# A change to a kernel

A Trainium2 kernel in raw Bass for eight cores. Each change is traced through the code before it is run; then its result is given, and at the end why.

## The inputs

From the reference program:

~~~python
kernel_name = 'mk_xattn_ffn_d2_seqx_r8_2bdd24'
~~~

The reference program's inputs, by name, type and shape, before any split over the cores:

~~~text
x: float32 [4, 256, 256]
ctx_1024: float32 [4, 256, 128]
mask_BxS2_bf1: bool [4, 256]
L0_xattn_Wq: float32 [256, 2048]
L0_xattn_Wk: float32 [128, 1024]
L0_xattn_Wv: float32 [128, 1024]
L0_xattn_Wo: float32 [2048, 256]
L0_ffn_gate_w: float32 [8, 256]
L0_ffn_w_gate: float32 [8, 256, 176]
L0_ffn_w_up: float32 [8, 256, 176]
L0_ffn_w_down: float32 [8, 176, 256]
L0_ffn_shgate_w: float32 [256]
L0_ffn_shw_gate: float32 [256, 352]
L0_ffn_shw_up: float32 [256, 352]
L0_ffn_shw_down: float32 [352, 256]
L1_xattn_in_proj_w: float32 [256, 128]
L1_xattn_conv_w: float32 [256, 1, 4]
L1_xattn_conv_b: float32 [256]
L1_xattn_x_proj_w: float32 [40, 256]
L1_xattn_dt_proj_w: float32 [256, 8]
L1_xattn_dt_proj_b: float32 [256]
L1_xattn_A_log: float32 [256, 16]
L1_xattn_D: float32 [256]
L1_ffn_gate_w: float32 [256, 768]
L1_ffn_up_w: float32 [256, 768]
L1_ffn_down_w: float32 [768, 256]
L1_ffn_gate_scale: float32 [768]
L1_ffn_up_scale: float32 [768]
L1_ffn_down_scale: float32 [256]
~~~

## The kernel

This version passes the check below. Parts that the changes do not touch are left out, as marked.

~~~python
from contextlib import ExitStack
import concourse.bass as bass
from concourse import mybir
F32 = mybir.dt.float32
BF16 = mybir.dt.bfloat16
U8 = mybir.dt.uint8
I32 = mybir.dt.int32
ALU = mybir.AluOpType
ACT = mybir.ActivationFunctionType
AX = mybir.AxisListType
P = 128
CORES = 8
B, T, D = 4, 256, 256
C = 128
HEADS, G = 16, 8
DB = D // P
ST = T // P
TB = T // P
OWN, OTHER = 0, 1
# ... lines 20 to 29 left out
ROUND = 768
ROUNDS = 3 * PART1 // ROUND
NS, RANK, TAPS = 16, 8, 4
XP = RANK + 2 * NS
ET = 2
PAIRS = NS // 2
# ... lines 36 to 40 left out
         -0.13674769705383674, 0.07836166801762622, -0.02958850739253811, 0.005253457797007794]
SMALL = [
    ("ident", P), ("in_w", ET * P), ("conv_w", ET * TAPS), ("conv_b", ET), ("xp_w", ET * XP), ("dt_w", ET * P), ("dt_b", ET),
    ("a_log", ET * NS), ("d_skip", ET), ("past_flag", 1), ("xp_scale", 1),
    ("g_scale", J1), ("u_scale", J1), ("route_w", DB * 10), ("lower", E * E),
]
EARLY = 4
SMALL_AT = {}
SMALL_COLS = 0
for _name, _n in SMALL:
# ... lines 51 to 60 stand in the diff
ITEMS = [(OTHER, k) for k in CHUNK_ORDER] + [(OWN, k) for k in CHUNK_ORDER]
# ... lines 62 to 69 stand in the diff
def build_program(nc, x, ctx_t, ctx_seq, wkv, wq, wo, ffn0, ffn1, small, mask, down_scale, bc_rows, out):
    stack = ExitStack()
    with stack:
        def sb(name, shape, dt=F32):
            return stack.enter_context(nc.sbuf_tensor(name, shape, dt))
        def sem(name):
            return stack.enter_context(nc.semaphore(name))
        sm = sb("sm", [P, SMALL_COLS])
        xs = sb("xs", [P, TB, D])
        ctx = sb("ctx", [P, T])
        seq = sb("seq", [P, T])
        wq_sb = sb("wq_sb", [P, 2, DB, HEADS // 2 * P])
        wo_sb = sb("wo_sb", [P, HEADS, D])
        w0 = [sb(f"w0_{k}", [P, FFN0_COLS]) for k in range(CHUNKS)]
        wkv_sb = w0[CHUNK_ORDER[-1]][:, 0:2 * G * P]
        raw1 = [sb(f"raw1_{n}", [P, PART1])[:, :] for n in ("gate", "up", "down")]
        mask_sb = sb("mask_sb", [P, T], U8)
# ... lines 87 to 92 left out
        ot = sb("ot", [P, G, 2, T])
        s_min = sb("s_min", [P, HEADS * TB])
        s_sum = sb("s_sum", [P, HEADS * TB])
        s_inv = sb("s_inv", [P, HEADS * TB])
        kt = sb("kt", [P, G, T])
        vv = sb("vv", [P, ST, G * P])
        pt = sb("pt", [P, 2, ST, 2, T])
        qt = sb("qt", [P, 2, 2, T])
        xn = sb("xn", [P, TB, D])
        bn = sb("bn", [P, TB, 6])
        mv = sb("mv", [P, TB, 2])
        rstd = sb("rstd", [P, TB])
        neg_half = sb("neg_half", [P, TB])
# ... lines 106 to 111 stand in the diff
        da = sb("da", [P, 2, 2, ET, T])
        ring = sb("ring", [P, 2, 2, ET, T])
        ypair = sb("ypair", [P, 2, ET, P])
        ys = sb("ys", [P, ET, P])
        yz = sb("yz", [P, ET, P])
        xp_rows = sb("xp_rows", [XP, T])
        b_rows = sb("b_rows", [P, BC_TURNS * BC, T])
        c_rows = sb("c_rows", [P, BC_TURNS * BC, P])
        acoef = sb("acoef", [P, ET, NS])
        dhalf = sb("dhalf", [P, ET])
        lg = sb("lg", [P, 10])
        ex = sb("ex", [P, TB, 10])
        gt, eq = sb("gt", [P, E, E]), sb("eq", [P, E, E])
        rk = sb("rk", [P, E])
        r1 = sb("r1", [P, 1])
        cm = sb("cm", [P, TB, 10])
        gcoef, ucoef = sb("gcoef", [P, J1]), sb("ucoef", [P, J1])
        largest = sb("largest", [P, 2, ROUNDS])
        nan_flag = sb("nan_flag", [P, 1])
# ... lines 131 to 137 stand in the diff
        x_parts = [qt_flat[:, D + i * P:D + (i + 1) * P].bitcast(BF16).rearrange("p (d t) -> p d t", d=DB) for i in range(3)]
        ring_flat = ring[:, :, :, :, :].rearrange("p a n e l -> p (a n e l)")
        hid1 = ring_flat[:, 0:HID1].rearrange("p (j n) -> p j n", j=J1)
        round16 = [raw1[k].bitcast(BF16) for k in range(2)]
        bank = [stack.enter_context(nc.psum_tensor(f"bank{i}", [P, 512], F32)) for i in range(8)]
        sums = [bank[1], bank[0]]
        misc = bank[1]
        tile1 = lambda n, j, count=1: bank[2 + 2 * (j // 2) + n][:, j % 2 * P:(j % 2 + count) * P]
        kt_fill = lambda i: kt[:, 2 * i:2 * i + 2, :].rearrange("p g t -> p (g t)")
        vv_fill = lambda i: vv[:, (i - 4) // 2, (i - 4) % 2 * 512:((i - 4) % 2 + 1) * 512]
        def small_(name):
            a, b = SMALL_AT[name]
            return sm[:, a:b]
# ... lines 151 to 159 stand in the diff
        bc_in = [sem(f"bc_in{i}") for i in range(NS // BC)]
        a_chain, v_chain, g_chain = sem("a_chain"), sem("v_chain"), sem("g_chain")
        inv_ready = sem("inv_ready")
        mv_ready, rstd_ready, xn_ready, xt_filled, xt_ready = (
            sem(n) for n in ("mv_ready", "rstd_ready", "xn_ready", "xt_filled", "xt_ready"))
        in_filled, conv_done, pre_tanh, pre_u, xp_filled, xp_ready, dt_filled, dt_read, pre_e, dt_ready, a_exp, coef_ready = (
            sem(n) for n in ("in_filled", "conv_done", "pre_tanh", "pre_u", "xp_filled", "xp_ready", "dt_filled",
                             "dt_read", "pre_e", "dt_ready", "a_exp", "coef_ready"))
        da_zero, da_ready, dbu_ready, scanned, times_c, y_init, y_added, y_done, yz_ready, yt_filled = (
            sem(n) for n in ("da_zero", "da_ready", "dbu_ready", "scanned", "times_c", "y_init", "y_added", "y_done", "yz_ready", "yt_filled"))
        fill_done, fill_copied, mbias_ready, many_ready = (sem(n) for n in ("fill_done", "fill_copied", "mbias_ready", "many_ready"))
        q_filled, q_ready = sem("q_filled"), sem("q_ready")
        s_filled, s_masked, p_exp, p_norm, t_filled, pt_ready, v_filled, ot_ready = (
            sem(n) for n in ("s_filled", "s_masked", "p_exp", "p_norm", "t_filled", "pt_ready", "v_filled", "ot_ready"))
        o_summed = [sem("o_summed_own"), sem("o_summed_other")]
        half_ready, xs_kept, y_times_z = sem("half_ready"), sem("xs_kept"), sem("y_times_z")
        lg_filled, lg_copied, eq_ready, lg_ready, lg_exp, shared_exp, pad_zero = (
            sem(n) for n in ("lg_filled", "lg_copied", "eq_ready", "lg_ready", "lg_exp", "shared_exp", "pad_zero"))
        g_filled, u_filled, h_tanh, cm_ready, h_ready, ht_filled, ht_ready, d_done = (
            sem(n) for n in ("g_filled", "u_filled", "h_tanh", "cm_ready", "h_ready", "ht_filled", "ht_ready", "d_done"))
        nan_ready = sem("nan_ready")
        z_tanh, round_step, q1_ready, x_middle, x_low, down_by_row, down_by_column = (
            sem(n) for n in ("z_tanh", "round_step", "q1_ready", "x_middle", "x_low", "down_by_row", "down_by_column"))
        g1_filled, u1_filled, h1_tanh, h1_ready, d1_done, out_ready = (
            sem(n) for n in ("g1_filled", "u1_filled", "h1_tanh", "h1_ready", "d1_done", "out_ready"))
        LN_ATT, LN_MOE_OTHER, LN_MOE_OWN, LN_Z_OTHER, LN_Z_OWN, LN_FP8 = range(6)
        XT_ATT, XT_OTHER, XT_OWN, XT_FP8 = range(4)
        side = lambda tb: 1 if tb == OTHER else 2
        BOTH = (OWN, OTHER)
        block = stack.enter_context(nc.Block())
        @block.sync
# ... lines 191 to 201 stand in the diff
                    sp.wait_ge(times_c, (k - BC_TURNS + 1) * BC // 2)
                sp.dma_start(b_rows[:, turn, :], bc_rows[n, :].unsqueeze(0).to_broadcast([P, BC, T])).then_inc(bc_in[k], 16)
                sp.dma_start(c_rows[:, turn, :], bc_rows[NS + k * BC:NS + (k + 1) * BC, T - P:T].unsqueeze(0)
                             .to_broadcast([P, BC, P])).then_inc(bc_in[k], 16)
            def w0_load(k):
# ... lines 207 to 227 stand in the diff
        @block.tensor
        def _(pe):
            mm, transpose = nc.tensor.matmul, nc.tensor.transpose
            def ln_transpose(n, target, blocks):
                pe.wait_ge(xn_ready, n + 1)
                for d in range(DB):
                    for i, tb in enumerate(blocks):
                        at = (d * len(blocks) + i) * P
                        last = transpose(target[:, at:at + P], xn[:, tb, d * P:(d + 1) * P], ident)
                last.then_inc(xt_filled, 1)
            def fill(i):
                b = bank[FILL_BANK[i]]
# ... lines 240 to 249 stand in the diff
            def keep_clock(n):
                for _ in range(n):
                    mm(bank[2][:, 0:P], half_ident[:, :], half_ident[:, :], start=True, stop=True)
            def dt_rows():
                pe.wait_ge(pre_u, ET)
                pe.wait_ge(small_in, 16)
                for e in range(ET):
                    last = mm(misc[0:XP, 0:T], xp_w[:, e * XP:(e + 1) * XP], uu[:, e, :], start=e == 0, stop=e == ET - 1)
                last.then_inc(xp_filled, 1)
            def dt_steps():
                pe.wait_ge(xp_ready, 1)
                for e in range(ET):
                    last = mm(misc[:, e * T:(e + 1) * T], dt_w[0:RANK, e * P:(e + 1) * P], xp_rows[0:RANK, :], start=True, stop=True)
# ... lines 263 to 269 stand in the diff
                    pe.wait_ge(q_ready, g)
                for h in range(2):
                    w = slice((2 * at + h) * P, (2 * at + h + 1) * P)
                    for d in range(DB):
                        last = mm(bank[2][:, h * T:(h + 1) * T], wq_sb[:, half, d, w], xnt[:, d, :], start=d == 0, stop=d == DB - 1)
                last.then_inc(q_filled, 1)
# ... lines 276 to 294 stand in the diff
                    for s in range(ST):
                        for tb in range(TB):
                            at = (s * TB + tb) * P
                            last = transpose(bank[5 + h][:, at:at + P], prob[:, g % PR, h, tb, s * P:(s + 1) * P], ident)
                    last.then_inc(t_filled, 1)
            def values(g):
                pe.wait_ge(pt_ready, 2 * (g + 1))
                if g:
                    pe.wait_ge(ot_ready, g)
                else:
                    pe.wait_ge(fill_copied, FILLS)
                for s in range(ST):
                    last = mm(bank[7][:, :], vv[:, s, g * P:(g + 1) * P], pt[:, g % 2, s, :, :].rearrange("p h t -> p (h t)"),
                              start=s == 0, stop=s == ST - 1)
                last.then_inc(v_filled, 1)
            def outputs(g, tb):
                pe.wait_ge(ot_ready, g + 1)
                if g == 0:
                    pe.wait_ge(wo_in, 16)
                    pe.wait_ge(dt_read, ET)
                for h in range(2):
                    last = mm(sums[tb][:, 0:D], ot[:, g, h, tb * P:(tb + 1) * P], wo_sb[:, 2 * g + h, :],
                              start=g == 0 and h == 0, stop=g == G - 1 and h == 1)
                last.then_inc(o_summed[tb], 1)
            pe.wait_ge(early_in, 16)
            pe.wait_ge(seq_in, 16)
# ... lines 321 to 348 stand in the diff
                    values(r - 2)
                if r == G:
                    outputs(LATE, OWN)
                if r == G + 1:
                    outputs(LATE + 2, OWN)
                if 1 <= r <= G:
                    prob_transposes(r - 1)
                if r >= 2:
                    outputs(r - 2, OTHER)
                    if r - 2 < LATE:
                        outputs(r - 2, OWN)
            def tokens_of(tb):
                ln_transpose(LN_MOE_OTHER if tb == OTHER else LN_MOE_OWN, bank[6 if tb == OTHER else 7], (tb,))
# ... lines 362 to 366 left out
            def gate_up(m):
# ... lines 368 to 371 left out
                for n, filled in enumerate((g_filled, u_filled)):
                    for d in range(DB):
                        at = (n * DB + d) * CH
                        last = mm(bank[2 + 2 * n + m % 2][:, 0:CH], xnt[:, d, tb * P:(tb + 1) * P], w0[k][:, at:at + CH],
                                  start=d == 0, stop=d == DB - 1)
                    last.then_inc(filled, 1)
            def hid_transposes(m):
# ... lines 379 to 383 left out
                for n in range(CB):
                    last = transpose(bank[6 + m % 2][:, n * P:(n + 1) * P], hid[:, m % HID, n * P:(n + 1) * P], ident)
# ... lines 386 to 396 left out
            for g in range(LATE + 3, G):
                outputs(g, OWN)
            tokens_of(OTHER)
            logits_of(OTHER)
# ... lines 401 to 419 left out
            mm(bank[0][:, 0:D], ident, xs[:, OWN, :], start=True, stop=False)
            for e in (OTHER, OWN):
                pe.wait_ge(yz_ready, 1 if e == OTHER else 2)
                last = mm(bank[0][:, e * P:(e + 1) * P], yz[:, e, :], half_ident[:, :], start=False, stop=e == OWN)
# ... lines 424 to 426 left out
            mm(bank[0][:, 0:D], ident, xs[:, OWN, :], start=True, stop=False)
            ln_transpose(LN_FP8, misc, (OWN,))
            keep_clock(WARM[2])
            pe.wait_ge(round_step, len(ROUND_STEPS))
            def hidden_part(pair, n, i):
                if i:
                    pe.wait_ge((x_middle, x_low)[i - 1], 1)
                for j in (2 * pair, 2 * pair + 1):
                    for d in range(DB):
                        at = 2 * d * ROUND + j * P
# ... lines 437 to 441 left out
            for pair in range(2):
                for n in range(2):
                    hidden_part(pair, n, 0)
            for pair in range(J1 // 2):
                for n in range(2):
                    for i in range(0 if pair == 2 else 1, 3):
                        hidden_part(pair, n, i)
            pe.wait_ge(down_by_row, 2)
            for j in range(J1):
                pe.wait_ge(h1_ready, j // 2 + 1)
                last = mm(bank[0][:, 0:D], hid1[:, j, :], raw1[2][:, j * D:(j + 1) * D], start=False, stop=j == J1 - 1)
            last.then_inc(d1_done, 1)
        @block.scalar
        def _(act):
            chain = [0]
            def link(ins):
                chain[0] += 1
                ins.then_inc(a_chain, 1)
                act.wait_ge(a_chain, chain[0])
            def copy(dst, src, scale=1.0):
                return nc.scalar.activation(dst, src, ACT.Copy, scale=scale)
# ... lines 463 to 468 stand in the diff
                if i < 4:
                    copy(kt_fill(i), bank[FILL_BANK[i]][:, :]).then_inc(fill_copied, 1)
                else:
                    if i == 4:
                        act.wait_ge(many_ready, 1)
                    copy(vv_fill(i), bank[FILL_BANK[i]][:, :], scale=mask_any[:, 0:1]).then_inc(fill_copied, 1)
            def q_copy(g):
                act.wait_ge(q_filled, g + 1)
                if g >= 2:
                    act.wait_ge(s_filled, 2 * (g - 1))
                copy(qt[:, g % 2, :, :].rearrange("p h t -> p (h t)"), bank[2][:, :]).then_inc(q_ready, 1)
            def softplus_parts():
# ... lines 481 to 484 left out
                nc.scalar.activation(dtt[:, :, :], th[:, :, :], ACT.Exp, scale=-1.0).then_inc(pre_e, 1)
# ... lines 486 to 491 left out
            def decay(p, i):
# ... lines 493 to 498 left out
                for e in range(ET):
                    nc.scalar.activation(da[:, p % 2, i, e, 1:T], dtt[:, e, 1:T], ACT.Exp, scale=acoef[:, e, v:v + 1]).then_inc(da_ready, 1)
            def prob_exp(g, h):
                act.wait_ge(s_masked, 2 * g + h + 1)
                for tb in range(TB):
                    i = (2 * g + h) * TB + tb
                    p = prob[:, g % PR, h, tb, :]
                    last = nc.scalar.activation(p, p, ACT.Exp, bias=s_min[:, i:i + 1], scale=-1.0, accum_out=s_sum[:, i:i + 1])
                last.then_inc(p_exp, 1)
            def pt_copy(g):
                for h in range(2):
                    act.wait_ge(t_filled, 2 * g + h + 1)
                    if g >= 2 and h == 0:
                        act.wait_ge(v_filled, g - 1)
                    copy(pt[:, g % 2, :, h, :], bank[5 + h][:, :].rearrange("p (s t) -> p s t", s=ST)).then_inc(pt_ready, 1)
# ... lines 514 to 533 stand in the diff
                    act.wait_ge(xp_filled, 1)
                    copy(xp_rows[:, :], misc[0:XP, 0:T], scale=small_("xp_scale")[0:XP, :]).then_inc(xp_ready, 1)
# ... lines 536 to 550 stand in the diff
                    ot_copy(r - 2)
                if pair is not None:
                    decay(pair, 1)
                if 1 <= r <= G:
                    pt_copy(r - 1)
            def tokens_copy(tb):
                act.wait_ge(xt_filled, (XT_OTHER if tb == OTHER else XT_OWN) + 1)
                copy(xnt[:, :, tb * P:(tb + 1) * P], bank[6 if tb == OTHER else 7][:, 0:D].rearrange("p (d t) -> p d t", d=DB)).then_inc(xt_ready, 1)
            def logits_exp(tb):
                act.wait_ge(lg_filled, side(tb))
                nc.scalar.activation(ex[:, tb, E:E + 1], sums[tb][:, E:E + 1], ACT.Exp, scale=-1.0).then_inc(shared_exp, 1)
            def gate_exp(tb):
                act.wait_ge(lg_ready, side(tb))
                nc.scalar.activation(ex[:, tb, 0:E], lg[:, 0:E], ACT.Exp).then_inc(lg_exp, 1)
            def hid_tanh(m):
# ... lines 566 to 570 left out
                nc.scalar.activation(hid[:, m % HID, 0:CH], bank[2 + m % 2][:, 0:CH], ACT.Tanh, scale=0.5).then_inc(h_tanh, 1)
            def hid_copy(m):
                act.wait_ge(ht_filled, m + 1)
                if m >= HT:
                    act.wait_ge(d_done, m - HT + 1)
                copy(hidt[:, m % HT, :, :].rearrange("p b t -> p (b t)"), bank[6 + m % 2][:, 0:CB * P]).then_inc(ht_ready, 1)
            def z_gate(tb, n):
                act.wait_ge(xn_ready, n + 1)
                nc.scalar.activation(yz[:, tb, :], xn[:, tb, 0:P], ACT.Tanh, scale=0.5).then_inc(z_tanh, 1)
            def scale_rows(half):
                act.wait_ge(down_by_column, half + 1)
                for j in range(half * J1 // 2, (half + 1) * J1 // 2):
                    w = raw1[2][:, j * D:(j + 1) * D]
                    last = nc.scalar.activation(w, w, ACT.Identity, scale=ucoef[:, j:j + 1])
# ... lines 585 to 595 stand in the diff
                if m == 1:
                    logits_exp(OWN)
                if m == 2:
                    gate_exp(OWN)
                if m in (5, 6):
                    scale_rows(m - 5)
                if m == Z_OTHER_AT_ITEM:
                    z_gate(OTHER, LN_Z_OTHER)
            z_gate(OWN, LN_Z_OWN)
            act.wait_ge(xt_filled, XT_FP8 + 1)
# ... lines 606 to 611 left out
        def _(dve):
# ... lines 613 to 618 left out
            def statistics(n, blocks, source=None):
# ... lines 620 to 626 left out
                v_.tensor_scalar(rstd[:, at].unsqueeze(2), mv[:, at, 1:2], EPS, None, ALU.add).then_inc(mv_ready, 1)
# ... lines 628 to 646 left out
            def coefficients():
                dve.wait_ge(a_exp, 1)
                v_.tensor_scalar(acoef[:, :, :], acoef[:, :, :], -1.0, None, ALU.mult)
                v_.tensor_scalar(gcoef[:, :], small_("g_scale"), -0.5, None, ALU.mult)
                v_.scalar_tensor_tensor(ucoef[:, :], small_("g_scale"), -0.5, small_("u_scale"), ALU.mult, ALU.mult)
                v_.tensor_scalar(half_ident[:, :], ident, 0.5, None, ALU.mult).then_inc(half_ready, 1)
                v_.tensor_scalar(dhalf[:, :], d_skip, 0.5, None, ALU.mult).then_inc(coef_ready, 1)
            def mask_parts():
                dve.wait_ge(mask_in, 16)
                v_.reduce_max(mask_any[:, :], mask_sb[:, :], AX.X).then_inc(many_ready, 1)
                v_.tensor_scalar(mask_bias[:, :], mask_sb[:, :], 1.0, MASKED, ALU.subtract, ALU.mult).then_inc(mbias_ready, 1)
# ... lines 658 to 671 left out
            def scan(p):
                chained = ring[:, p % 2, :, :, :].rearrange("p n e l -> p (n e l)")
                dve.wait_ge(da_ready, 2 * ET * (p + 1))
                dve.wait_ge(dbu_ready, p + 1)
                v_.tensor_tensor_scan(chained, da[:, p % 2, :, :, :].rearrange("p n e l -> p (n e l)"), chained, 0.0,
                                      ALU.mult, ALU.add).then_inc(scanned, 1)
            def multiply_c(p):
                dve.wait_ge(scanned, p + 1)
                own = ring[:, p % 2, :, :, T - P:T]
                at = 2 * p % (BC_TURNS * BC)
                v_.tensor_tensor(own if p else ypair[:, :, :, :], own, c_rows[:, at:at + 2, :].unsqueeze(2).to_broadcast([P, 2, ET, P]),
                                 ALU.mult).then_inc(times_c, 1)
            def sum_y():
                dve.wait_ge(y_init, ET)
                dve.wait_ge(y_added, PAIRS - 1)
                link(v_.tensor_tensor(ys[:, :, :], ys[:, :, :], ypair[:, 0, :, :], ALU.add))
                v_.tensor_tensor(ys[:, :, :], ys[:, :, :], ypair[:, 1, :, :], ALU.add).then_inc(y_done, 1)
            def mask_scores(g):
                if g == 0:
                    dve.wait_ge(mbias_ready, 1)
                for h in range(2):
# ... lines 693 to 695 left out
                    for tb in range(TB):
                        i = (2 * g + h) * TB + tb
                        last = v_.tensor_tensor_reduce(
                            out=prob[:, g % PR, h, tb, :], in0=bank[3 + h][:, tb * T:(tb + 1) * T], in1=mask_bias[:, :],
# ... lines 700 to 705 left out
            def rounding(i):
                n, step = ROUND_STEPS[i]
                k, at = divmod(n * ROUND, PART1)
                w = raw1[k][:, at:at + ROUND]
                if step == 0:
                    dve.wait_ge(ffn1_in[k], 16)
                if i:
                    dve.wait_ge(round_step, i)
                if step == 0:
                    last = v_.tensor_scalar(expo.bitcast(I32), w.bitcast(I32), 0x7F800000, None, ALU.bitwise_and)
                elif step == 1:
                    last = v_.tensor_scalar(expo, expo, 2.0 ** -6, ROUNDER, ALU.max, ALU.mult)
                elif step == 2:
                    last = v_.tensor_tensor_reduce(out=w, in0=w, in1=expo, scale=1.0, scalar=0.0, op0=ALU.add, op1=ALU.max,
                                                   accum_out=largest[:, 0, n:n + 1])
                else:
                    rounded = round16[k][:, 2 * at:2 * at + ROUND] if k < 2 else w
                    last = v_.tensor_tensor_reduce(out=rounded, in0=expo, in1=w, scale=1.0, scalar=0.0, op0=ALU.subtract, op1=ALU.max,
                                                   accum_out=largest[:, 1, n:n + 1])
                last.then_inc(round_step, 1)
            def overflow_flag():
                dve.wait_ge(round_step, len(ROUND_STEPS))
                both = largest[:, :, 0:2 * PART1 // ROUND]
                link(v_.tensor_scalar(both[:, 0, :], both[:, 0, :], 256.0 * ROUNDER, None, ALU.subtract))
                link(v_.tensor_tensor(both[:, 0, :], both[:, 0, :], both[:, 1, :], ALU.max))
                link(v_.reduce_max(nan_flag[:, :], both[:, 0, :], AX.X))
                v_.tensor_scalar(nan_flag[:, :], nan_flag[:, :], 7.3e35, 0.0, ALU.mult, ALU.mult).then_inc(nan_ready, 1)
            def heads_sum(tb, n):
                dve.wait_ge(o_summed[tb], G)
                link(v_.tensor_tensor(xs[:, tb, :], xs[:, tb, :], sums[tb][:, 0:D], ALU.add))
# ... lines 736 to 746 stand in the diff
                pair = PAIR_IN_ROUND[r]
                if r < G:
                    mask_scores(r)
                if r == 0:
                    coefficients()
                    invert_sums(0)
                    softplus(0)
                if r == 1:
                    softplus(1)
                    invert_sums(1)
                    softplus(2)
                    steps_of_time()
                if pair is not None:
                    scan(pair)
                if 2 <= r < G:
# ... lines 762 to 767 stand in the diff
            normalise(LN_MOE_OWN, (OWN,))
            def shared_gate(tb):
                dve.wait_ge(shared_exp, side(tb))
                e = ex[:, tb, E:E + 1]
                link(v_.tensor_scalar(e, e, 1.0, None, ALU.add))
                link(v_.reciprocal(e, e))
                v_.tensor_scalar(cm[:, tb, E:E + 1], e, 0.5, None, ALU.mult).then_inc(cm_ready, 1)
            def gates(tb):
                dve.wait_ge(lg_filled, side(tb))
                last = v_.tensor_copy(lg[:, :], sums[tb][:, 0:10])
                last.then_inc(lg_copied, 1)
                dve.wait_ge(lg_copied, side(tb))
                logits = lg[:, 0:E]
                a = logits.unsqueeze(1).to_broadcast([P, E, E])
                c = logits.unsqueeze(2).to_broadcast([P, E, E])
                v_.tensor_tensor(gt[:, :, :], a, c, ALU.is_gt)
                v_.tensor_tensor(eq[:, :, :], a, c, ALU.is_equal)
                link(v_.reduce_max(r1[:, :], logits, AX.X))
                eq_flat = eq[:, :, :].rearrange("p e j -> p (e j)")
                v_.tensor_tensor(eq_flat, eq_flat, small_("lower"), ALU.mult).then_inc(eq_ready, 1)
                v_.tensor_scalar(logits, logits, r1[:, 0:1], None, ALU.subtract).then_inc(lg_ready, 1)
                dve.wait_ge(eq_ready, side(tb))
                link(v_.tensor_tensor(gt[:, :, :], gt[:, :, :], eq[:, :, :], ALU.add))
                link(v_.reduce_sum(rk[:, :], gt[:, :, :], AX.X))
                link(v_.tensor_scalar(rk[:, :], rk[:, :], 1.5, None, ALU.is_lt))
                dve.wait_ge(lg_exp, side(tb))
                weights = ex[:, tb, 0:E]
                link(v_.tensor_tensor(weights, weights, rk[:, :], ALU.mult))
                link(v_.reduce_sum(r1[:, :], weights, AX.X))
                link(v_.reciprocal(r1[:, :], r1[:, :]))
                v_.tensor_scalar(cm[:, tb, 0:E], weights, r1[:, 0:1], 0.5, ALU.mult, ALU.mult).then_inc(cm_ready, 1)
            def hidden(m):
# ... lines 800 to 802 left out
                link(v_.scalar_tensor_tensor(h, h, 1.0, bank[2 + m % 2][:, 0:CH], ALU.add, ALU.mult))
                dve.wait_ge(u_filled, m + 1)
                dve.wait_ge(cm_ready, 2 * side(tb) - (k == SHARED))
                for e, lo, hi in [(2 * k, 0, HE), (2 * k + 1, HE, CH)] if k != SHARED else [(E, 0, CH)]:
                    last = v_.scalar_tensor_tensor(hid[:, m % HID, lo:hi], bank[4 + m % 2][:, lo:hi], cm[:, tb, e:e + 1],
# ... lines 808 to 813 left out
            def residual(tb, n):
                dve.wait_ge(d_done, ITEMS_OF[tb][-1] + 1)
                if tb == OTHER:
                    link(v_.tensor_tensor(xs[:, tb, :], xs[:, tb, :], sums[tb][:, 0:D], ALU.add))
                    statistics(n, (tb,))
                else:
                    keep_residual(n, sums[OWN][:, 0:D])
            def multiply_y(tb):
                dve.wait_ge(y_done, 1)
                dve.wait_ge(xn_ready, (LN_Z_OTHER if tb == OTHER else LN_Z_OWN) + 1)
                v_.tensor_tensor(ys[:, tb, :], ys[:, tb, :], xn[:, tb, 0:P], ALU.mult).then_inc(y_times_z, 1)
            def gate_y(tb):
                g = yz[:, tb, :]
                dve.wait_ge(y_times_z, side(tb))
# ... lines 828 to 846 stand in the diff
                if m == Z_OTHER_AT_ITEM:
                    normalise(LN_Z_OTHER, (OTHER,), P)
                    multiply_y(OTHER)
                    gate_y(OTHER)
            residual(OWN, LN_Z_OWN)
            normalise(LN_Z_OWN, (OWN,), P)
            multiply_y(OWN)
            gate_y(OWN)
            dve.wait_ge(yt_filled, 1)
            keep_residual(LN_FP8, bank[0][:, 0:D])
# ... lines 857 to 869 left out
            v_.tensor_copy(xs[:, OWN, :], bank[0][:, 0:D]).then_inc(out_ready, 1)
        @block.gpsimd
        def _(pool):
# ... lines 873 to 884 left out
            def overflow(n):
                k, at = divmod(n * ROUND, PART1)
                w = raw1[k][:, at:at + ROUND]
                pool.wait_ge(round_step, ROUND_STEPS.index((n, 3)) + 1)
                if n != ROUND_ORDER[0]:
                    pool.wait_ge(q1_ready, ROUND_ORDER.index(n))
                link(gp.tensor_scalar(nan_part, w, 7.3e35, 0.0, ALU.mult, ALU.mult))
                gp.tensor_tensor(w, nan_part, w, ALU.add).then_inc(q1_ready, 1)
            def scale_down(half):
                if half == 0:
                    pool.wait_ge(dsc_in, 16)
                    pool.wait_ge(q1_ready, 2)
                w = raw1[2][:, half * PART1 // 2:(half + 1) * PART1 // 2].rearrange("p (j d) -> p j d", d=D)
                gp.tensor_tensor(w, w, dscale[:, :].unsqueeze(1).to_broadcast([P, J1 // 2, D]), ALU.mult).then_inc(down_by_column, 1)
            def times_b(p):
# ... lines 900 to 908 left out
                gp.tensor_tensor(ring[:, p % 2, :, :, :], dtu[:, :, :].unsqueeze(1).to_broadcast([P, 2, ET, T]),
                                 b_rows[:, at:at + 2, :].unsqueeze(2).to_broadcast([P, 2, ET, T]), ALU.mult).then_inc(dbu_ready, 1)
# ... lines 911 to 915 left out
            def normalise_scores(g):
# ... lines 917 to 919 left out
                gp.tensor_tensor(p, p, s_inv[:, i:i + 2 * TB].unsqueeze(2).to_broadcast([P, 2 * TB, T]), ALU.mult).then_inc(p_norm, 2)
            inverse_root(LN_ATT, OWN, OTHER)
            for r in range(G + 1):
                if r < G:
                    normalise_scores(r)
                if r >= 2:
                    add_pair = PAIR_IN_ROUND[r]
# ... lines 927 to 932 left out
            inverse_root(LN_MOE_OTHER, OTHER, OTHER)
            inverse_root(LN_MOE_OWN, OWN, OWN)
            add_y(PAIRS - 1)
# ... lines 936 to 939 left out
            inverse_root(LN_Z_OTHER, OTHER, OTHER)
            inverse_root(LN_Z_OWN, OWN, OWN)
            inverse_root(LN_FP8, OWN, OWN)
def kernel(x, ctx_1024, mask_BxS2_bf1, L0_xattn_Wq, L0_xattn_Wk, L0_xattn_Wv, L0_xattn_Wo, L0_ffn_gate_w, L0_ffn_w_gate,
# ... lines 944 to 954 left out
    def swapped(w, half, axis):
        return np.roll(np.asarray(w), -P * half, axis=axis)
    wkv = np.concatenate([np.asarray(L0_xattn_Wk), np.asarray(L0_xattn_Wv)], axis=1)
# ... lines 958 to 961 left out
    cut = lambda w: w.reshape(DB, P, CHUNKS, CH).transpose(2, 1, 0, 3).reshape(CHUNKS, P, DB * CH)
# ... lines 963 to 969 left out
    def weights(half):
        own = lambda w, axis=0: swapped(w, half, axis)
        dt_w[:RANK] = own(L1_xattn_dt_proj_w).T
        parts = {
            "ident": np.eye(P, dtype=f32), "in_w": own(L1_xattn_in_proj_w).T, "xp_w": blocks(own(np.asarray(L1_xattn_x_proj_w).T)), "dt_w": dt_w,
            "a_log": blocks(own(L1_xattn_A_log)), "conv_w": blocks(own(np.asarray(L1_xattn_conv_w).reshape(ET * P, TAPS))),
# ... lines 976 to 978 left out
            "past_flag": np.full((P, 1), half, f32),
        }
        return {
            "wkv": wkv,
            "wq": own(L0_xattn_Wq).reshape(DB, P, 2, HEADS // 2 * P).transpose(2, 1, 0, 3),
# ... lines 984 to 991 left out
    xa, ctx, mask = np.asarray(x), np.asarray(ctx_1024), np.asarray(mask_BxS2_bf1).view(np.uint8)
    given = []
    for core in range(CORES):
        b, half = divmod(core, 2)
        past = ctx[b, 0:P] if half else np.zeros((P, C), f32)
        tokens = swapped(swapped(xa[b], half, 0), half, 1).reshape(TB, P, D).transpose(1, 0, 2)
        mine = by_half[half]
        arrays = {
            "x": tokens, "ctx_t": ctx[b].T, "ctx_seq": np.concatenate([past, ctx[b, half * P:(half + 1) * P]]).T,
            **{n: mine[n] for n in ("wkv", "wq", "wo", "ffn0", "ffn1", "small")}, "mask": mask[b], "down_scale": mine["down_scale"],
# ... lines 1002 to 1010 left out
~~~

## The check

Each version is built for the chip and then run in the instruction-level simulator with its race detector on. The run must end, and the outputs must be finite and agree with the reference within bounds. A version can fail by a data race, a semaphore race, a deadlock, NaN or inf, wrong values, a read of memory that it has not written, or a refusal by the build. The simulator fills memory that was never written with NaN and refuses most reads of bytes that still belong to an earlier tile.

## Change 1, to the kernel above

~~~diff
--- before.py
+++ after.py
@@ -51,10 +51,9 @@
     SMALL_AT[_name] = (SMALL_COLS, SMALL_COLS + _n)
     SMALL_COLS += _n
 ROUNDS_ATT = G + 2
-PAIR_IN_ROUND = (None, None, 0, 1, 2, 3, 4, 5, 6, None)
-LAST_PAIR_AT_ITEM = 1
+PAIR_IN_ROUND = (None, None, 0, 1, 2, 3, 4, 5, 6, 7)
 FILLS = 8
-FILL_BANK = (3, 4, 5, 6, 7, 5, 6, 7)
+FILL_BANK = (5, 6, 7, 5, 6, 7, 5, 6)
 LATE = 1
 SHARED = CHUNKS - 1
 CHUNK_ORDER = (SHARED, 0, 1, 2, 3)
@@ -62,8 +61,9 @@
 ITEMS_OF = [[m for m, (tb, _) in enumerate(ITEMS) if tb == block] for block in (OWN, OTHER)]
 ROUND_ORDER = (4, 5, 0, 1, 2, 3)
 ROUND_STEPS = [(n, step) for n in ROUND_ORDER for step in range(4)]
-ROUND_AT_ITEM = (2, 2, 4, 4, 4, 3, 3, 2, 0, 0)
-assert sum(ROUND_AT_ITEM) == len(ROUND_STEPS)
+ROUND_IN_ROUND = (0, 0, 0, 0, 2, 2, 2, 3, 3, 0)
+ROUND_AT_ITEM = (0, 0, 2, 2, 2, 2, 2, 2, 0, 0)
+assert sum(ROUND_IN_ROUND) + sum(ROUND_AT_ITEM) == len(ROUND_STEPS)
 ROUNDER = 1.5 * 2.0 ** 20
 WARM = (4, 4, 1)
 Z_OTHER_AT_ITEM = 8
@@ -106,6 +106,7 @@
         half_ident = sb("half_ident", [P, P])
         xc_th = sb("xc_th", [P, 2, ET, T])
         xc, th = xc_th[:, 0, :, :], xc_th[:, 1, :, :]
+        expo = xc_th[:, :, :, :].rearrange("p a e l -> p (a e l)")[:, 0:ROUND]
         uu = sb("uu", [P, ET, T])
         dtt = sb("dtt", [P, ET, T])
         dtu = sb("dtu", [P, ET, T])
@@ -131,7 +132,7 @@
         HID, HT = 4, 2
         hid = prob[:, :, :, :, :].rearrange("p a h t n -> p (a h t n)")[:, 0:HID * CB * P].rearrange("p (k n) -> p k n", k=HID)
         kt_flat = kt[:, :, :].rearrange("p g t -> p (g t)")
-        expo, nan_part = kt_flat[:, 0:ROUND], kt_flat[:, ROUND:2 * ROUND]
+        nan_part = kt_flat[:, 0:ROUND]
         hidt = pt[:, :, :, :, :].rearrange("p a s h t -> p (a s h t)")[:, 0:HT * CB * P].rearrange("p (k b t) -> p k b t", k=HT, b=CB)
         qt_flat = qt[:, :, :, :].rearrange("p a h t -> p (a h t)")
         x_left = qt_flat[:, 0:D].rearrange("p (d t) -> p d t", d=DB)
@@ -151,9 +152,10 @@
         ident, in_w, xp_w, dt_w = (small_(n) for n in ("ident", "in_w", "xp_w", "dt_w"))
         conv_w, conv_b, dt_b, d_skip = (small_(n) for n in ("conv_w", "conv_b", "dt_b", "d_skip"))
         past_flag, route_w = small_("past_flag"), small_("route_w")
-        early_in, small_in, seq_in, ctx_in, x_in, wk_in, wv_in, mask_in, dsc_in, wo_in = (
-            sem(n) for n in ("early_in", "small_in", "seq_in", "ctx_in", "x_in", "wk_in", "wv_in", "mask_in", "dsc_in", "wo_in"))
-        wq_in = [sem(f"wq_in{i}") for i in range(4)]
+        early_in, small_in, seq_in, ctx_in, x_in, wv_in, mask_in, dsc_in, wo_in = (
+            sem(n) for n in ("early_in", "small_in", "seq_in", "ctx_in", "x_in", "wv_in", "mask_in", "dsc_in", "wo_in"))
+        wk_in = [sem(f"wk_in{i}") for i in range(2)]
+        wq_in = [sem(f"wq_in{i}") for i in range(3)]
         w0_in = [sem(f"w0_in{k}") for k in range(CHUNKS)]
         ffn1_in = [sem(f"ffn1_in{i}") for i in range(3)]
         rows_out, out_done = sem("rows_out"), sem("out_done")
@@ -191,11 +193,11 @@
         def _(sp):
             sp.dma_start(xs[:, :, :], x).then_inc(x_in, 16)
             sp.dma_start(ctx[:, :], ctx_t).then_inc(ctx_in, 16)
-            sp.dma_start(wkv_sb[:, 0:G * P], wkv[:, 0:G * P]).then_inc(wk_in, 16)
-            sp.dma_start(wq_sb[:, 0, :, 0:4 * P], wq[0][:, :, 0:4 * P]).then_inc(wq_in[0], 16)
-            sp.dma_start(mask_sb[:, :], mask.unsqueeze(0).to_broadcast([P, T])).then_inc(mask_in, 16)
+            sp.dma_start(wkv_sb[:, 0:2 * P], wkv[:, 0:2 * P]).then_inc(wk_in[0], 16)
+            sp.dma_start(wq_sb[:, 0, :, 0:2 * P], wq[0][:, :, 0:2 * P]).then_inc(wq_in[0], 16)
+            sp.dma_start(wkv_sb[:, 2 * P:G * P], wkv[:, 2 * P:G * P]).then_inc(wk_in[1], 16)
+            sp.dma_start(wq_sb[:, 0, :, 2 * P:8 * P], wq[0][:, :, 2 * P:8 * P]).then_inc(wq_in[1], 16)
             sp.dma_start(wkv_sb[:, G * P:], wkv[:, G * P:]).then_inc(wv_in, 16)
-            sp.dma_start(wq_sb[:, 0, :, 4 * P:8 * P], wq[0][:, :, 4 * P:8 * P]).then_inc(wq_in[1], 16)
             def bc_load(k):
                 n, turn = slice(k * BC, (k + 1) * BC), slice(k % BC_TURNS * BC, (k % BC_TURNS + 1) * BC)
                 if k >= BC_TURNS:
@@ -207,21 +209,22 @@
                 sp.dma_start(w0[k][:, :], ffn0[k]).then_inc(w0_in[k], 16)
             sp.wait_ge(xp_ready, 1)
             sp.dma_start(bc_rows, xp_rows[RANK:XP, :]).then_inc(rows_out, 16)
-            sp.dma_start(wq_sb[:, 1, :, 0:4 * P], wq[1][:, :, 0:4 * P]).then_inc(wq_in[2], 16)
             sp.wait_ge(rows_out, 16)
             bc_load(0)
+            sp.dma_start(wq_sb[:, 1, :, :], wq[1]).then_inc(wq_in[2], 16)
             sp.dma_start(wo_sb[:, :, :], wo).then_inc(wo_in, 16)
-            sp.dma_start(wq_sb[:, 1, :, 4 * P:8 * P], wq[1][:, :, 4 * P:8 * P]).then_inc(wq_in[3], 16)
             bc_load(1)
-            for k in CHUNK_ORDER[:-1]:
-                w0_load(k)
             for k in (2, 0, 1):
                 sp.dma_start(raw1[k], ffn1[k]).then_inc(ffn1_in[k], 16)
+            bc_load(2)
+            for k in CHUNK_ORDER[:2]:
+                w0_load(k)
+            bc_load(3)
+            for k in CHUNK_ORDER[2:4]:
+                w0_load(k)
             sp.dma_start(dscale[:, :], down_scale.unsqueeze(0).to_broadcast([P, D])).then_inc(dsc_in, 16)
             sp.wait_ge(fill_done, FILLS)
             w0_load(CHUNK_ORDER[-1])
-            bc_load(2)
-            bc_load(3)
             sp.wait_ge(out_ready, 1)
             sp.dma_start(out, xs[:, OWN, :]).then_inc(out_done, 16)
             sp.wait_ge(out_done, 16)
@@ -240,10 +243,12 @@
                 if FILL_BANK[i] in FILL_BANK[:i]:
                     pe.wait_ge(fill_copied, max(j for j in range(i) if FILL_BANK[j] == FILL_BANK[i]) + 1)
                 if i < 4:
+                    pe.wait_ge(wk_in[i > 0], 16)
                     for g in (2 * i, 2 * i + 1):
                         last = mm(b[:, g % 2 * T:(g % 2 + 1) * T], wkv_sb[:, g * P:(g + 1) * P], ctx[:, :], start=True, stop=True)
                 else:
                     t, half = divmod(i - 4, 2)
+                    pe.wait_ge(wv_in, 16)
                     last = mm(b[:, :], ctx[:, t * P:(t + 1) * P], wkv_sb[:, G * P + half * 512:G * P + (half + 1) * 512],
                               start=True, stop=True)
                 last.then_inc(fill_done, 1)
@@ -263,7 +268,7 @@
                 last.then_inc(dt_filled, 1)
             def queries(g):
                 half, at = divmod(g, G // 2)
-                pe.wait_ge(wq_in[g // 2], 16)
+                pe.wait_ge(wq_in[2 if half else g > 0], 16)
                 if g == 0:
                     pe.wait_ge(xt_ready, XT_ATT + 1)
                 else:
@@ -276,19 +281,17 @@
             def scores(g):
                 pe.wait_ge(q_ready, g + 1)
                 for h in range(2):
-                    if g == 0:
-                        pe.wait_ge(fill_copied, h + 1)
-                    else:
+                    if g:
                         pe.wait_ge(s_masked, 2 * (g - 1) + h + 1)
-                    if g in (1, 2, 3) and h == 0:
-                        pe.wait_ge(fill_copied, g // 2 * 2 + 2)
+                    if g % 2 == 0 and h == 0:
+                        pe.wait_ge(fill_copied, g // 2 + 1)
                     for tb in range(TB):
                         last = mm(bank[3 + h][:, tb * T:(tb + 1) * T], qt[:, g % 2, h, tb * P:(tb + 1) * P], kt[:, g, :], start=True, stop=True)
                     last.then_inc(s_filled, 1)
             def prob_transposes(g):
                 for h in range(2):
                     if g == 0:
-                        pe.wait_ge(fill_copied, 6 + h)
+                        pe.wait_ge(fill_copied, FILLS - 1 + h)
                     else:
                         pe.wait_ge(pt_ready, 2 * (g - 1) + h + 1)
                     pe.wait_ge(p_norm, 2 * g + h + 1)
@@ -321,28 +324,24 @@
             for e in range(ET):
                 last = mm(misc[:, e * T:(e + 1) * T], in_w[:, e * P:(e + 1) * P], seq[:, :], start=True, stop=True)
             last.then_inc(in_filled, 1)
+            ln_transpose(LN_ATT, bank[0], BOTH)
             pe.wait_ge(ctx_in, 16)
-            pe.wait_ge(wk_in, 16)
             fill(0)
-            ln_transpose(LN_ATT, bank[0], BOTH)
-            fill(1)
             queries(0)
-            fill(2)
-            fill(3)
             for r in range(ROUNDS_ATT):
                 if r < G:
                     scores(r)
                 if r == 0:
                     dt_rows()
-                    pe.wait_ge(wv_in, 16)
-                    fill(4)
-                    fill(5)
+                    fill(1)
                 if r + 1 < G:
                     queries(r + 1)
                 if r == 0:
                     dt_steps()
-                    fill(6)
-                    fill(7)
+                    fill(2)
+                if r == 1:
+                    for i in range(3, FILLS):
+                        fill(i)
                 if r == G + 1:
                     outputs(LATE + 1, OWN)
                 if r >= 2:
@@ -463,6 +462,7 @@
             early = SMALL_AT[SMALL[EARLY][0]][0]
             act.dma_start(sm[:, 0:early], small[:, 0:early]).then_inc(early_in, 16)
             act.dma_start(seq[:, :], ctx_seq).then_inc(seq_in, 16)
+            act.dma_start(mask_sb[:, :], mask.unsqueeze(0).to_broadcast([P, T])).then_inc(mask_in, 16)
             act.dma_start(sm[:, early:], small[:, early:]).then_inc(small_in, 16)
             def fill_copy(i):
                 act.wait_ge(fill_done, i + 1)
@@ -514,20 +514,17 @@
             def ot_copy(g):
                 act.wait_ge(v_filled, g + 1)
                 copy(ot[:, g, :, :].rearrange("p h t -> p (h t)"), bank[7][:, :]).then_inc(ot_ready, 1)
-            fill_copy(0)
             act.wait_ge(xt_filled, XT_ATT + 1)
             copy(xnt[:, :, :], bank[0][:, :].rearrange("p (d t) -> p d t", d=DB)).then_inc(xt_ready, 1)
-            fill_copy(1)
+            fill_copy(0)
             q_copy(0)
-            fill_copy(2)
-            fill_copy(3)
-            act.wait_ge(small_in, 16)
-            nc.scalar.activation(acoef[:, :, :].rearrange("p e n -> p (e n)"), small_("a_log"), ACT.Exp).then_inc(a_exp, 1)
             for e in range(ET):
                 act.wait_ge(conv_done, e + 1)
                 nc.scalar.activation(th[:, e, :], xc[:, e, :], ACT.Tanh, scale=0.5).then_inc(pre_tanh, 1)
+            act.wait_ge(small_in, 16)
+            nc.scalar.activation(acoef[:, :, :].rearrange("p e n -> p (e n)"), small_("a_log"), ACT.Exp).then_inc(a_exp, 1)
             for r in range(ROUNDS_ATT):
-                pair = PAIR_IN_ROUND[r + 1] if r + 1 < ROUNDS_ATT else PAIRS - 1
+                pair = PAIR_IN_ROUND[r + 1] if r + 1 < ROUNDS_ATT else None
                 if r < G:
                     prob_exp(r, 0)
                 if r == 0:
@@ -536,15 +533,16 @@
                 if r < G:
                     prob_exp(r, 1)
                 if r == 0:
-                    fill_copy(4)
-                    fill_copy(5)
+                    fill_copy(1)
                 if r + 1 < G:
                     q_copy(r + 1)
                 if r == 0:
                     softplus_parts()
-                    fill_copy(6)
-                    fill_copy(7)
+                    fill_copy(2)
                     own_inputs()
+                if r == 1:
+                    for i in range(3, FILLS):
+                        fill_copy(i)
                 if pair is not None:
                     decay(pair, 0)
                 if r >= 2:
@@ -585,11 +583,11 @@
                 last.then_inc(down_by_row, 1)
             tokens_copy(OTHER)
             logits_exp(OTHER)
-            gate_exp(OTHER)
             for m in range(len(ITEMS) + 1):
                 if m < len(ITEMS):
                     hid_tanh(m)
                 if m == 0:
+                    gate_exp(OTHER)
                     tokens_copy(OWN)
                 if m >= 1:
                     hid_copy(m - 1)
@@ -736,11 +734,11 @@
                 statistics(n, (tb,))
             dve.wait_ge(x_in, 16)
             statistics(LN_ATT, BOTH)
-            mask_parts()
             normalise(LN_ATT, BOTH)
             dve.wait_ge(early_in, 16)
             conv(0)
             conv(1)
+            mask_parts()
             gated_inputs(0)
             gated_inputs(1)
             for r in range(ROUNDS_ATT):
@@ -762,6 +760,8 @@
                     invert_sums(r)
                 if pair is not None:
                     multiply_c(pair)
+                for i in range(ROUND_IN_ROUND[r]):
+                    rounding(sum(ROUND_IN_ROUND[:r]) + i)
             heads_sum(OTHER, LN_MOE_OTHER)
             normalise(LN_MOE_OTHER, (OTHER,))
             heads_sum(OWN, LN_MOE_OWN)
@@ -828,19 +828,17 @@
                 dve.wait_ge(z_tanh, side(tb))
                 v_.scalar_tensor_tensor(g, g, 1.0, ys[:, tb, :], ALU.add, ALU.mult).then_inc(yz_ready, 1)
             shared_gate(OTHER)
-            gates(OTHER)
             for m in range(len(ITEMS)):
                 hidden(m)
+                if m == 0:
+                    gates(OTHER)
                 if m == 2:
                     shared_gate(OWN)
                     gates(OWN)
-                if m == LAST_PAIR_AT_ITEM:
-                    scan(PAIRS - 1)
-                    multiply_c(PAIRS - 1)
-                if m == LAST_PAIR_AT_ITEM + 1:
+                if m == 1:
                     sum_y()
                 for i in range(ROUND_AT_ITEM[m]):
-                    rounding(sum(ROUND_AT_ITEM[:m]) + i)
+                    rounding(sum(ROUND_IN_ROUND) + sum(ROUND_AT_ITEM[:m]) + i)
                 if m == Z_OTHER_AT_ITEM - 1:
                     overflow_flag()
                     residual(OTHER, LN_Z_OTHER)
~~~

### Trace

1. Hunks in order.
- Constants: `PAIR_IN_ROUND` gains pair 7 in round 9, and `LAST_PAIR_AT_ITEM` goes. `FILL_BANK` becomes (5,6,7,5,6,7,5,6). Rounding is split by `ROUND_IN_ROUND` and `ROUND_AT_ITEM`.
- `expo` moves from `kt` to `xc_th`. `nan_part` moves to `kt_flat[:, 0:768]`.
- Semaphores: `wk_in` becomes two, `wq_in` three.
- SP: K and wq loads are re-cut, the mask load leaves, and `bc_load(2)` and `bc_load(3)` move between the ffn loads.
- PE: `fill`, `queries`, `scores`, `prob_transposes` waits; fills spread over rounds 0 and 1.
- ACT: mask DMA, copy order, `a_exp` after the tanh, decay(7) in round 8, `gate_exp(OTHER)` after `hid_tanh(0)`.
- DVE: `mask_parts` after the convolutions, rounding inside rounds, `gates(OTHER)` after `hidden(0)`, `sum_y` at m=1.

2. Rounding counts. `ROUND_IN_ROUND` sums to 2+2+2+3+3 = 12 and `ROUND_AT_ITEM` to 6*2 = 12, giving 24 = 6*4. Round 4 issues i=0,1, round 8 issues 9,10,11, item 2 starts at 12, and item 7 ends at 23. `overflow_flag` runs at m=7 after the loop of roundings, so its wait for 24 is met by earlier instructions.

3. Does `expo` overwrite live `xc` or `th`? It covers columns 0..767 of 1024, that is `xc` and `th` of e=0. The first write is in DVE round 4. The DVE uses (`conv`, `gated_inputs`, `steps_of_time`) end by round 1. The ACT uses end with `softplus_parts`/`own_inputs` in ACT round 0. Decay(0) follows them on ACT, and `dve.wait_ge(da_ready, 2 * ET * (p + 1))` in round 2 puts DVE after them. Step 0 of the next part rewrites `expo` only after `dve.wait_ge(round_step, i)`, hence after the previous step 3 read it.

4. `nan_part` over `kt` groups 0..2: the printed pool order has the overflow work nowhere before `inverse_root(LN_MOE_OWN...)`; its call lines are left out. If it stood in the attention loop, the passing version would have stalled there, because rounding then began after the loop and pool work feeds that loop. After `heads_sum(OWN)` every score has been read, so the `kt` bytes are dead.

5. Part sizes: ROUNDS 6 implies PART1 = 1536. Parts 4 and 5 are in `raw1[2]`, part 0 in `raw1[0]`. SP sends ffn1 in order 2,0,1 before `bc_load(2)`, so round 4's `ffn1_in[2]` does not depend on a blocked SP.

6. SP stalls. Four `bc_in` and NS=16 give BC=4; BC_TURNS is left out, taken as 2. `bc_load(2)` waits `times_c` 2, reached in DVE round 3. `bc_load(3)` waits 4, round 5. Pairs 4 and 6 are scanned in rounds 6 and 8, so their rows can come in time. `wq[1]` and `wo` precede both waits. With `times_c` 2, scan(1) is past, which waited for `dbu_ready` 2, so `b_rows` were read. There is no cycle here.

7. Fills. fill(0) writes bank 5 after `wk_in[0]` (columns 0:256, exactly groups 0,1). fill(1), fill(2), fill(3) wait `wk_in[1]`; fills 4 to 7 wait `wv_in`. Bank reuse: fill(3) waits `fill_copied` 1, fill(4) 2, fill(5) 3, fill(6) 4, fill(7) 5. ACT copies 0 before the rounds, 1 and 2 in round 0, 3..7 in round 1, in the same order.

8. Readers of fills. scores(0) waits 1, scores(2) 2, scores(4) 3, scores(6) 4; fill i covers groups 2i and 2i+1, and odd g inherits. Banks 3 and 4 no longer hold fills, so g=0 has no bank wait to make. `prob_transposes(0)` waits 7 for bank 5 (fill 6) and 8 for bank 6 (fill 7). `values(0)` waits 8, covering fill 5 in bank 7.

9. Deadlock in rounds 0 and 1? PE: scores(0), `dt_rows`, fill(1), queries(1), `dt_steps`, fill(2). ACT: prob_exp(0,0), xp copy, prob_exp(0,1), fill_copy(1), q_copy(1), softplus parts, fill_copy(2). Each ACT wait names PE or DVE work issued without needing a later ACT step. Round 1: PE scores(1), queries(2), fills 3..7; ACT q_copy(2), copies 3..7, then `pt_copy(0)`. fill(6) needs copy 3, available after fill(3). `many_ready` comes from `mask_parts`, before DVE's rounds. The `wq_in` index is 0 for g=0, 1 for 1..3, 2 for 4..7, matching columns 0:256, 256:1024 and the second half.

10. `act.wait_ge(small_in, 16)` now stands after the tanh. Formerly `pre_tanh` implied that the late small columns had landed. Does `gated_inputs` read one, such as `past_flag`? Those lines are left out. On PE the explicit `pe.wait_ge(small_in, 16)` stays in `dt_rows`. `coefficients` waits `a_exp`, which still follows `small_in`, and softplus comes after it on DVE. The ACT copy with `xp_scale` also comes after the wait. What stays open is a late column read in `gated_inputs` without its own wait.

11. Pair 7. ACT issues decay(7) in round 8 (`PAIR_IN_ROUND[9]`), total `da_ready` 32, as scan(7) in round 9 needs. Its slot was used by pair 5, scanned in round 7. Pool `add_y(PAIRS - 1)` stays after the inverse roots; scan(7) needs only `times_b(7)`, whose call is left out. If it came after `inverse_root(LN_MOE_OTHER...)`, which needs DVE's later `heads_sum`, a cycle would form. The printed tail shows no `times_b` between the loop and `add_y(7)`, so a place in the loop fits. `sum_y` at m=1 needs `y_added` 7; pool reaches that after the MOE roots, all fed by DVE before item 0.

12. `hidden(0)` before `gates(OTHER)`: m=0 is SHARED, so `cm_ready` needed is 2*1-1 = 1, from `shared_gate(OTHER)`. hidden(1) needs 2, given by gates at m=0. `ex` and `lg` follow the same chain: gates waits `lg_exp`, and ACT has `gate_exp` directly after `hid_tanh(0)`, which needs `g_filled`. `tokens_copy(OWN)` came after `hid_tanh(0)` before too, so PE already issues gate_up(0) ahead of it.

13. Could the down product overwrite the logits in bank 0 while `gates(OTHER)` copies them? The product needs `ht_ready` 1, from `hid_copy(0)` at m=1 on ACT, behind `gate_exp(OTHER)`, which waits `lg_ready`, issued after `dve.wait_ge(lg_copied, side(tb))`. That orders the read before the write, and likewise keeps the engines off the bank together.

14. The mask DMA on ACT still raises `mask_in`, awaited in `mask_parts`; `mask_scores(0)` waits `mbias_ready`. No buffer grows.

15. Weighing: no printed line fails. The riskiest new access is `expo` over `xc_th`, closed by the `da_ready` wait before round 4; the bank 0 logits read is closed by `lg_ready` into `hid_copy(0)`. Residual risk lies in the hidden `gated_inputs` (a race on a small column) and the hidden place of `times_b(7)`. The forecast is a pass.

Verdict before the run: it passes the check (chance of passing: 77 in 100).

### Result

The version passed the check. It also gave the right result on a Trainium2 chip.

## Why change 1 passed

A near version deadlocked:

~~~text
DeadlockException: Deadlock detected!
simulate(): machine quiescent with 37 timeline(s) still parked — deadlock:
  core 0 I-1043: parked on SemWait { wait: SyncWait { sync_type: semaphore, id: 165, ant_name: Some("s_filled"), wait_mode: sem_ge_imm, wait_value: Some(2), wait_reg: None }, receive_overhead_ns: 7 }
  core 0 I-113: parked on SemWait { wait: SyncWait { sync_type: semaphore, id: 160, ant_name: Some("fill_copied"), wait_mode: sem_ge_imm, wait_value: Some(2), wait_reg: None }, receive_overhead_ns: 29 }
[cut]
~~~

From that version to this one:

~~~diff
--- before.py
+++ after.py
@@ -282,10 +282,8 @@
                 pe.wait_ge(q_ready, g + 1)
                 for h in range(2):
-                    if g == 0:
-                        pe.wait_ge(fill_copied, h + 1)
-                    else:
+                    if g:
                         pe.wait_ge(s_masked, 2 * (g - 1) + h + 1)
-                    if g in (1, 2, 3) and h == 0:
-                        pe.wait_ge(fill_copied, g // 2 * 2 + 2)
+                    if g % 2 == 0 and h == 0:
+                        pe.wait_ge(fill_copied, g // 2 + 1)
                     for tb in range(TB):
                         last = mm(bank[3 + h][:, tb * T:(tb + 1) * T], qt[:, g % 2, h, tb * P:(tb + 1) * P], kt[:, g, :], start=True, stop=True)
@@ -586,9 +584,9 @@
             tokens_copy(OTHER)
             logits_exp(OTHER)
-            gate_exp(OTHER)
             for m in range(len(ITEMS) + 1):
                 if m < len(ITEMS):
                     hid_tanh(m)
                 if m == 0:
+                    gate_exp(OTHER)
                     tokens_copy(OWN)
                 if m >= 1:
~~~

PE runs its queue in program order. In round 0 it now issues `scores(r)` first and `fill(1)` after `dt_rows()`. Only `fill(0)` precedes `scores(0)`, so no wait inside `scores(0)` may ask for more than one copied fill. `if g % 2 == 0 and h == 0:` with `pe.wait_ge(fill_copied, g // 2 + 1)` asks for exactly 1. That covers `kt` groups 0 and 1. No bank wait is needed for g=0, because the new `FILL_BANK` leaves banks 3 and 4 free.

The near version kept `pe.wait_ge(fill_copied, h + 1)`. At h=1 PE waited for 2, a count that needs `fill(1)` from later in its own queue. The message shows this: `fill_copied` with wait value 2, and `s_filled` with wait value 2, likely a consumer of the second head's scores. The rule, that a wait must be met by work not queued behind it, follows from the code and the message.

The second differing place would likely form another cycle (not run separately). With `gate_exp(OTHER)` before the item loop, ACT waits `lg_ready` from `gates(OTHER)`. DVE now issues that after `hidden(0)`, which needs the tanh of `hid_tanh(0)`, queued behind `gate_exp` on ACT. Issuing `gate_exp(OTHER)` after `hid_tanh(0)` opens it.

The trace in hindsight. The forecast was right. Steps 7 to 9 decided it: they derive the bank reuse, the counts 1, 2, 3, 4 in `scores`, and the issue order of rounds 0 and 1. Steps 12 and 13 close the `gate_exp` order. Steps 4, 10 and 11 rested on left-out lines (the `overflow` calls, `gated_inputs`, the place of `times_b(7)`), step 6 took BC_TURNS as 2, and steps 12 and 13 took the unprinted waits of `hid_tanh` and of the down product. The simulator's pass settles the doubts over a small column in `gated_inputs` and a cycle through `times_b(7)` for the simulated run; the chip's right result is a separate observation.

To carry over. When work that feeds a counted semaphore is moved later on an in-order queue, recount every wait on that queue before the new position: none may ask for a count that the moved work supplies. Do the same for a pair of engines when one side's step moves behind another.
